# A change to a kernel

A Trainium2 kernel in raw Bass. Each change is traced through the code before it is run; then its result is given, and at the end why.

## The inputs

From the reference program:

~~~python
kernel_name = 'mk_adaln_ffn_d2_seqx_r8_70a462'
~~~

The reference program's inputs, by name, type and shape:

~~~text
x: float32 [128, 32, 256]
itok_B_1_198: int32 [128]
itok_Bx257_0_4111: int32 [128, 257]
itok_B_37_3939: int32 [128]
L0_cond_weights: float32 [200, 32, 32]
L0_ffn_gate_weight: float32 [8, 256]
L0_ffn_gate_lora_A: float32 [16, 256]
L0_ffn_gate_lora_B: float32 [8, 16]
L0_ffn_gate_up_proj: float32 [8, 256, 256]
L0_ffn_down_proj: float32 [8, 128, 256]
L0_ffn_gup_lora_A: float32 [8, 16, 256]
L0_ffn_gup_lora_B: float32 [8, 256, 16]
L0_ffn_down_lora_A: float32 [8, 16, 128]
L0_ffn_down_lora_B: float32 [8, 256, 16]
L1_cond_Wq: float32 [256, 256]
L1_cond_Wk: float32 [128, 256]
L1_cond_Wv: float32 [128, 256]
L1_cond_Wo: float32 [256, 256]
L1_cond_q_norm_scale: float32 [32]
L1_cond_k_norm_scale: float32 [32]
L1_cond_k_blocks: float32 [4112, 4, 16, 32]
L1_cond_v_blocks: float32 [4112, 4, 16, 32]
L1_ffn_w_router: float32 [2, 256]
L1_ffn_w_fc: float32 [2, 1024, 256]
L1_ffn_w_proj: float32 [2, 256, 1024]
~~~

## The kernel

This version passes the check below. Parts that the changes do not touch are left out, as marked.

~~~python
from contextlib import ExitStack
import numpy as np
import concourse.bass as bass
from concourse import mybir
from concourse.alu_op_type import AluOpType as ALU
F32 = mybir.dt.float32
I32 = mybir.dt.int32
ACT = mybir.ActivationFunctionType
AX = mybir.AxisListType
P = 128
B, T, D = 128, 32, 256
NT = B * T // P
BT = P // T
NX = 5
E0, I0, R0 = 8, 128, 16
E1, H1 = 2, 1024
N0 = (2 * B * T + E0 * (P - 1)) // P + 1
N1 = (B * T + E1 * (P - 1)) // P
H, G, HD = 8, 4, 32
KW = G * HD
BLK, NBLK, NPHYS = 16, 257, 4112
WIN = 128
NR = 11
NE = 3
QR = 4
KR = (WIN + T + QR - 1) // QR + 1
NK = QR * KR
OFF = WIN + QR - 2
KP = 64 + KR
RING = 8
KV_LAG = 10
NG = B // 8
NH = H + G
RW = D + 2
QK = NH * HD
SCALE = 256.0 ** -0.5
EPS = 1e-6
BIG = 65536.0
TWO_PI = 2 * np.pi
# ... lines 40 to 42 left out
def constants():
    at, cols, n = {}, [], 0
    p = np.arange(P)
    def put(name, a):
        nonlocal n
        a = np.broadcast_to(np.asarray(a, np.float32), (P, np.shape(a)[-1]))
        at[name] = (n, n + a.shape[1])
        cols.append(a)
        n += a.shape[1]
# ... lines 52 to 64 left out
    put("quad", np.tile(np.arange(QR), NR)[None, :])
# ... lines 66 to 73 left out
    def __init__(self, eng, sem):
        self.eng, self.sem, self.base, self.n = eng, sem, 0, 0
    def mark(self, ins):
        self.n += 1
        ins.then_inc(self.sem, 1)
    def join(self):
        self.eng.wait_ge(self.sem, self.base + self.n)
    def link(self, ins):
        self.mark(ins)
        self.join()
    def enter(self, k, per_round):
        self.start = self.base + self.n
        self.base, self.n, self.per_round = self.start + k * per_round, 0, per_round
    def leave(self, rounds):
        assert self.n == self.per_round, (self.n, self.per_round)
        self.base, self.n = self.start + rounds * self.per_round, 0
class Step:
    def __init__(self, s, r, q, n, unroll, full):
        self.s, self.r, self.q, self.n, self.unroll, self.full = s, r, q, n, unroll, full
    def has(self, off):
        return self.full or 0 <= self.s + off < self.n
    def slot(self, off=0):
        return (self.q + off) % self.unroll
    def turn(self, off=0):
        return self.r + (self.q + off) // self.unroll
def skewed(eng, n, unroll, lead, lag, chain=None, per_round=0):
    rounds = (n - lead - lag) // unroll
    for s in range(-lead, lag):
        yield Step(s, s // unroll, s % unroll, n, unroll, False)
    with eng.Fori(0, rounds) as k:
        if chain:
            chain.enter(k, per_round)
        for u in range(lag, lag + unroll):
            yield Step(k * unroll + u, k + u // unroll, u % unroll, n, unroll, True)
        if chain:
            chain.leave(rounds)
    for s in range(lag + rounds * unroll, n + lag):
        yield Step(s, s // unroll, s % unroll, n, unroll, False)
def unrolled(n, unroll, lead, lag):
    for s in range(-lead, n + lag):
        yield Step(s, s // unroll, s % unroll, n, unroll, False)
def wait(eng, sem, value):
    if isinstance(value, int):
        if value <= 0:
            return
    else:
        assert value.min_val >= 1, value.min_val
    eng.wait_ge(sem, value)
def col(ap, i, n=1):
    return ap[:, bass.ds(i, n)]
def build(nc, at, x, kv_lens, table, cond, consts, cond_w, gate_t, gate_a, gate_bt, gup, down, gup_a, gup_bt,
          down_a, down_bt, wqkv, wo, norm_scale, cache, router1, fc, proj, out):
    with ExitStack() as ctx:
        def sb(name, shape, dt=F32):
            return ctx.enter_context(nc.sbuf_tensor(name, shape, dt))
        def dram(name, shape, dt=F32):
            return nc.dram_tensor(name, shape, dt, kind="Internal").ap()
        def sem(name):
            return ctx.enter_context(nc.semaphore(name))
        def sems(name, n):
            return [sem(f"{name}{i}") for i in range(n)]
        bank = [ctx.enter_context(nc.psum_tensor(f"bank{i}", [P, 512], F32)) for i in range(8)]
# ... lines 136 to 142 left out
        rows = sb("rows", [P, NT * RW])
# ... lines 144 to 147 left out
        work = sb("work", [P, 10240])
        wqkv_sb = sb("wqkv_sb", [P, 2 * 512])
# ... lines 150 to 163 left out
        guard = sb("guard", [P, 2])
# ... lines 165 to 176 left out
        def c(name):
            a, b = at[name]
            return cst[:, a:b]
        ident = c("ident")
# ... lines 181 to 240 left out
        kv = [kvring[:, k * 1024:k * 1024 + 1024] for k in range(RING)]
        sc = [work[:, 8192 + k * 2 * NK:8192 + (k + 1) * 2 * NK] for k in range(2)]
        pr = [work[:, 8848 + k * 2 * NK:8848 + (k + 1) * 2 * NK] for k in range(2)]
        mn, sm, ri = ([work[:, 9504 + k * 8 + j * 4:9506 + k * 8 + j * 4] for j in range(2)] for k in range(3))
        pn = [work[:, k * 1024:k * 1024 + 1024] for k in range(4)]
        pen = [work[:, 4096 + k * 168:4096 + k * 168 + NK] for k in range(4)]
        kt = [work[:, 4800 + k * 2 * NK:4800 + (k + 1) * 2 * NK] for k in range(2)]
        pt = [wqkv_sb[0:KP, k * 512:k * 512 + 512] for k in range(2)]
        ot = [route[:, 1280 + k * 256:1536 + k * 256] for k in range(2)]
        qb = [cosine[:, k * 256:k * 256 + 256] for k in range(2)]
        junk = [sine[:, k * 256:k * 256 + 256] for k in range(2)]
        wdiff = wr1[:, 0:D]
        kbank, sbank, tbank, vbank = bank[0], [bank[1:3], bank[3:5]], bank[5], bank[6:8]
        s4_in = sems("kv_rows_in", RING)
        s4_qb = sems("att_q_in", 2)
        s4_pen = sems("att_penalty_in", 4)
        s4_rr = sem("att_ranks_read")
# ... lines 258 to 295 left out
        onehot0, onehot1 = route[:, 1024:1280], route[:, 1024:1024 + 2 * E1]
        def stage3_drained(eng):
            eng.wait_ge(s3_tq, NT)
            for k in range(4):
                eng.wait_ge(s3_st[k], 16 * NT // 4)
                eng.wait_ge(s3_sc[k], 16 * NT // 4)
        @block.sync
        def _(sp):
# ... lines 304 to 317 left out
            def store_y(g):
                sp.wait_ge(s1_yc, BT * g + BT)
                sp.dma_start(y_dram.rearrange("(i p) d -> p i d", p=P)[:, BT * g:BT * g + BT, :],
                             rows[:, BT * g * RW:(BT * g + BT) * RW].rearrange("p (i d) -> p i d", d=RW)[:, :, 0:D]).then_inc(s_yst, 16)
# ... lines 322 to 326 left out
            for g in range(NT // BT - 2, NT // BT):
                store_y(g)
            sp.dma_start(wqkv_sb[:], wqkv).then_inc(s_w, 16)
            sp.dma_start(wo_sb[:], wo).then_inc(s_w, 16)
            sp.dma_start(nscale[:], norm_scale).then_inc(s_w, 16)
# ... lines 332 to 351 left out
            for b in range(B):
                if b % BT == 0:
                    tile = b // BT
                    wait(sp, s4_s, BT * (tile - 1))
                    sp.dma_start(qb[tile % 2], qt[:, tile * 256:tile * 256 + 256]).then_inc(s4_qb[tile % 2], 16)
                offset = nc.s_assert_within(sp.value_load(offset_i[0:1, b:b + 1]), 0, OFF,
                                            skip_runtime_bounds_check_because="offsets lie in the table")
                wait(sp, s4_ttr, 2 * (b - 3))
                sp.dma_start(pen[b % 4], c("window")[:, bass.ds(offset, NK)]).then_inc(s4_pen[b % 4], 16)
            def fc_weights(tile):
                expert = nc.s_assert_within(sp.value_load(te1[0:1, tile:tile + 1]), 0, E1 - 1,
                                            skip_runtime_bounds_check_because="tile experts are clamped")
                wait(sp, s6_f, 2 * tile - 2)
                sp.dma_start(fc_s[tile % 2], fc[:, bass.ds(expert * 2048, 2048)]).then_inc(s6_fc[tile % 2], 16)
# ... lines 366 to 379 left out
        def _(pool):
            def gather(dst, src, index, done, bound=None):
                kw = {} if bound is None else {"bounds_check": bound, "oob_is_err": False}
                pool.indirect_dma_start(dst, None, src, bass.IndirectOffsetOnAxis(ap=index, axis=0), **kw).then_inc(done, 16)
            def scatter(dst, src, index, done, bound=None):
                kw = {} if bound is None else {"bounds_check": bound, "oob_is_err": False}
                pool.indirect_dma_start(dst, bass.IndirectOffsetOnAxis(ap=index, axis=0), src, None, **kw).then_inc(done, 16)
            pool.wait_ge(s_cond, 16)
            gather(cw_buffer, cond_w.rearrange("s c d -> s (c d)"), cond_i[:, 0:1], s_cwg)
            def stage_blocks(k):
                gather(block_buffer, cache_blocks, entry_i[:, k:k + 1], s_stg)
            def copy_blocks(k):
                pool.wait_ge(s_stg, 16 * (k + 1))
                pool.dma_start(copies_blocks[k], block_buffer).then_inc(s_stw, 16)
# ... lines 394 to 419 left out
            def cached(i):
                wait(pool, s4_pv, 2 * (i - RING + 1))
                gather(kv[i % RING], cache_quads, read_i[:, i:i + 1], s4_in[i % RING], NPHYS * BLK // QR - 1)
            def written(i):
                pool.wait_ge(s4_in[i % RING], 32 * (i // RING) + 16)
                gather(kv[i % RING], copies_quads, read_i[:, B // 2 + i:B // 2 + i + 1], s4_in[i % RING], NE * B * BLK // QR - 1)
            for k in range(4):
# ... lines 427 to 444 left out
            pool.wait_ge(s_zw1, 16)
            def scatter_tile(i):
                pool.wait_ge(s_slot, i // 2 + 2)
                pool.wait_ge(s4_wc, i + 1)
                scatter(slots1, rows[:, i * RW:i * RW + RW], slot_i[:, 2 * NT + i:2 * NT + i + 1], s_sc1)
            stage3_drained(pool)
# ... lines 451 to 453 left out
            for s in range(B + 20):
                i = s // 2 - 3 + RING
                if s % 2 == 0 and RING <= i < B // 2:
                    cached(i)
                if s % 2 == 1 and RING <= i - 1 < B // 2:
                    wait(pool, s4_pv, min(s - 4, B))
                    written(i - 1)
                if s % 8 in (6, 0) and s >= 22:
                    wait(pool, s4_tp, min(s - 2, B))
                    scatter_tile(2 * ((s - 22) // 8) + (s % 8 == 0))
# ... lines 464 to 466 left out
            for i in range(-2, N1):
                m = i + 2
                if m < N1:
                    pool.wait_ge(s6_in[m % 4], 16 * (m // 4) + 16)
                    wait(pool, s6_e, m - 3)
                    wait(pool, s6_st[m % 2], 16 * (m // 2 - 1))
                    pool.tensor_copy(meta[m % 4].bitcast(I32), ys[m % 4][:, D:RW].bitcast(I32)).then_inc(s6_m, 1)
                if 0 <= i + 1 < N1:
                    pool.wait_ge(s6_m, i + 2)
# ... lines 476 to 481 left out
        def _(act):
            ch = Chain(act, s_ac)
            for st in unrolled(NT, 4, 2, 1):
                if st.has(2):
                    tile = st.s + 2
                    act.wait_ge(s1_y, tile + 1)
                    act.activation(col(rows, tile * RW, D), bank[tile % 2][:, 0:D], ACT.Copy).then_inc(s1_yc, 1)
                if st.has(0):
                    act.wait_ge(s1_yt, st.s + 1)
# ... lines 491 to 513 left out
            for st in skewed(act, N0, 4, 3, 5):
# ... lines 515 to 519 left out
                if st.has(-3):
                    q = st.slot(-3) % 2
                    act.wait_ge(s2_ta, st.s - 2)
                    wait(act, s2_d, st.s - 4)
                    act.activation(hat[q], bank[4 + q][:, 0:P], ACT.Copy).then_inc(s2_tac, 1)
            act.wait_ge(s_ang, 1)
            act.activation(sine[:], sine[:], ACT.Sin).then_inc(s_rope, 1)
            act.activation(cosine[:], cosine[:], ACT.Sin).then_inc(s_rope, 1)
            for st in skewed(act, NT, 4, 2, 6):
                if st.has(1):
                    q = st.slot(1) % 2
                    act.wait_ge(s3_t, st.s + 2)
                    wait(act, s3_q, st.s)
                    act.activation(x1t[q], bank[q][:, 0:D], ACT.Copy).then_inc(s3_tc, 1)
                if st.has(-1):
                    q = st.slot(-1)
# ... lines 536 to 538 left out
                if st.has(-5):
                    act.wait_ge(s3_tq, st.s - 4)
                    act.activation(col(qt, (st.s - 5) * 2 * P, 2 * P).rearrange("p (b h t) -> p h b t", b=BT, h=2),
                                   bank[4 + st.slot(-5) % 2][:, 0:2 * P].rearrange("p (h b t) -> p h b t", h=2, b=BT),
                                   ACT.Copy, scale=-SCALE).then_inc(s3_tqc, 1)
                if st.has(-2):
                    q = st.slot(-2)
                    act.wait_ge(s3_q, st.s - 1)
                    wait(act, s3_sc[q], 16 * st.turn(-2))
                    act.activation(qkv[q][:, QK:512], pbank[q][:, QK:512], ACT.Copy).then_inc(s3_v, 1)
                    act.wait_ge(s3_ms, st.s - 1)
                    wait(act, s3_xn, st.s - 3)
                    act.activation(sd[q % 2], ms[q % 2], ACT.Sqrt, bias=c("eps"), scale=1.0 / HD).then_inc(s3_sd, 1)
            stage3_drained(act)
            for st in skewed(act, B, 8, 5, 12):
                if st.has(-3):
                    q = st.slot(-3) % 2
                    act.wait_ge(s4_tp, st.s - 2)
                    wait(act, s4_pv, st.s - 4)
                    act.activation(pt[q], tbank[0:KP, :], ACT.Copy).then_inc(s4_tpc, 1)
                if st.q % 4 == 3 and st.has(-7):
                    tile, t = 2 * st.turn(-7) + st.slot(-7) // 4, st.slot(-7) // 4
                    act.wait_ge(s4_pv, BT * (tile + 1))
                    act.activation(ot[t], vbank[t][:, 0:D], ACT.Copy).then_inc(s4_oc, 1)
                if st.q % 4 == 1 and st.has(-9):
                    tile, t = 2 * st.turn(-9) + st.slot(-9) // 4, st.slot(-9) // 4
                    act.wait_ge(s4_w, tile + 1)
                    act.activation(col(rows, tile * RW, D), vbank[t][:, D:2 * D], ACT.Copy).then_inc(s4_wc, 1)
                if st.has(2):
                    q = st.slot(2) % 2
                    act.wait_ge(s4_ttr, 2 * (st.s + 3))
                    wait(act, s4_pn, st.s + 1)
                    for g in range(2):
                        act.activation(pr[q][:, g * NK:g * NK + NK], sc[q][:, g * NK:g * NK + NK], ACT.Exp,
                                       bias=mn[q][:, g:g + 1], scale=-1.0, accum_out=sm[q][:, g:g + 1]).then_inc(s4_ex, 1)
            for st in skewed(act, 2 * N1, 8, 3, 2):
                if st.q % 2 == 1 and st.has(3):
                    tile, tile_slot, t = 4 * st.turn(3) + st.slot(3) // 2, st.slot(3) // 2, st.slot(3) // 2 % 2
                    act.wait_ge(s6_t, tile + 1)
                    wait(act, s6_f, 2 * tile - 2)
                    act.activation(yst[t], bank[7 * t][:, 0:D], ACT.Copy).then_inc(s6_tc, 1)
                    act.wait_ge(s6_m, tile + 1)
                    wait(act, s6_w, tile - 1)
                    act.activation(ew[t], meta[tile_slot][:, 1:2], ACT.Exp).then_inc(s6_e, 1)
                if st.has(2):
                    h = st.s + 2
                    act.wait_ge(s6_f, h + 1)
                    wait(act, s6_l, h - 1)
                    act.activation(half[st.slot(2) % 2], bank[1 + st.slot(2) % 2][:, :], ACT.Copy, scale=0.5).then_inc(s6_h, 1)
                    act.wait_ge(s6_l, h + 1)
                    wait(act, s6_p, h - 1)
                    act.activation(av[st.slot(2) % 2], lk[st.slot(2) % 2], ACT.Square).then_inc(s6_a, 1)
        @block.tensor
        def _(pe):
# ... lines 593 to 598 left out
            pe.wait_ge(s_diag, 1)
            pe.matmul(bank[6][:, :], c("ones"), diag, start=True, stop=True).then_inc(s_er, 1)
            pe.wait_ge(s1_bd, 16 * BT)
            pe.wait_ge(s_gatec, 1)
# ... lines 603 to 631 left out
            def fold(e):
                wait(pe, s_foldc, 2 * (e - 1))
                for h in range(2):
                    pe.matmul(bank[e % 2][:, h * 256:h * 256 + 256], lora_gup_a[:, e * D + h * P:e * D + h * P + P],
                              lora_gup_b[:, e * 256:e * 256 + 256], start=True, stop=True)
                pe.matmul(bank[2 + e % 2][:, 0:D], lora_down_a[:, e * I0:e * I0 + I0],
                          lora_down_b[:, e * D:e * D + D], start=True, stop=True).then_inc(s_fold, 1)
# ... lines 639 to 664 left out
            def turn_indices():
                pe.wait_ge(s_turn, 1)
                pe.wait_ge(s2_tac, N0)
                pe.transpose(bank[4][:, P:2 * P], dest_b, ident)
                for w in range(2):
                    pe.matmul(bank[4][:, 2 * P + w * B // 2:2 * P + (w + 1) * B // 2], in_pair[w], c("couple"), start=True, stop=True)
                pe.matmul(bank[4][:, 3 * P:4 * P], c("ones"), offset_diag, start=True, stop=True).then_inc(s_turned, 1)
                pe.wait_ge(s_idx, 1)
            pe.wait_ge(s_te0, 1)
            pe.wait_ge(s_folded, 2 * E0)
            def expert_of(te, tile, n):
                v = pe.value_load(te[0:1, bass.ds(tile, 1)])
                return nc.s_assert_within(v, 0, n - 1, skip_runtime_bounds_check_because="tile experts are clamped")
# ... lines 678 to 735 left out
            def group_ranks(g):
                pe.wait_ge(s_oh, g + 2)
                pe.matmul(kbank[:, 448:448 + 2 * E1], c("before"), onehot1, start=True, stop=False)
                pe.matmul(kbank[:, 448 + E1:448 + 2 * E1], c("ones"), onehot1[:, 0:E1], start=False, stop=True)
                for i in range(2):
                    mm = pe.matmul(kbank[:, 464:464 + E1], c("ones"), onehot1[:, i * E1:i * E1 + E1],
                                   start=(i == 0), stop=(i == 1))
                mm.then_inc(s_rank, 1)
            for st in skewed(pe, B, 16, 4, 19):
                if st.q % 2 == 0 and st.has(4):
                    q, pair = st.slot(4), 8 * st.turn(4) + st.slot(4) // 2
                    pe.wait_ge(s4_in[q // 2], 32 * st.turn(4) + 32)
                    wait(pe, s4_ktc, pair)
                    if st.q % 8 == 4 and st.has(-20):
                        pe.wait_ge(s4_rr, 2 * st.turn(-20) + st.slot(-20) // 8 + 1)
                    if st.q % 8 == 2 and st.has(-18):
                        group_ranks(2 * st.turn(-18) + st.slot(-18) // 8)
                    for r in range(QR):
                        mm = pe.transpose(kbank[:, r * KP:r * KP + KP], kv[q // 2][0:KP, r * 256:r * 256 + KW], ident[0:KP, 0:KP])
                    mm.then_inc(s4_kt, 1)
                elif st.q % 8 == 2 and st.has(-18):
                    pe.wait_ge(s4_ktc, B // 2)
                    pe.wait_ge(s4_rr, (st.s - 18) // 8)
                    group_ranks((st.s - 18) // 8)
                if st.has(3):
                    q, set_ = st.slot(3), st.slot(3) % 2
                    t, tile, pair = q // 4 % 2, 4 * st.turn(3) + q // 4, 8 * st.turn(3) + q // 2
                    pe.wait_ge(s4_ktc, pair + 1)
                    if q % 4 == 0:
                        pe.wait_ge(s4_qb[t], 16 * (2 * st.turn(3) + q // 8) + 16)
                    wait(pe, s4_ttr, 2 * (st.s + 2))
                    for g in range(G):
                        p0 = HD * g
                        mm = pe.matmul(sbank[set_][g // 2][64 * (g % 2):64 * (g % 2) + 64, 0:NK],
                                       qb[t][p0:p0 + HD, q % 4 * 64:q % 4 * 64 + 64],
                                       kt[q // 2 % 2][p0:p0 + HD, (q % 2) * NK:(q % 2) * NK + NK], start=True, stop=True)
                    mm.then_inc(s4_s, 1)
                if st.q % 4 == 0 and st.has(-8):
                    tile, t = 4 * st.turn(-8) + st.slot(-8) // 4, st.slot(-8) // 4 % 2
# ... lines 775 to 779 left out
                if st.has(-2):
                    q, couple = st.slot(-2), st.slot(-2) // 2 % 4
                    pe.wait_ge(s4_pn, st.s - q % 2)
                    wait(pe, s4_tpc, st.s - 2)
                    if st.has(-3):
                        wait(pe, s4_pv, st.s - 3)
                    if st.has(-3) and st.slot(-3) % 4 == 0:
                        wait(pe, s4_wc, 4 * st.turn(-3) + st.slot(-3) // 4 - 1)
                    for r in range(QR):
                        mm = pe.transpose(tbank[0:KP, r * P:r * P + P],
                                          pn[couple][:, (q % 2) * 512 + r * P:(q % 2) * 512 + r * P + KP], ident)
                    mm.then_inc(s4_tp, 1)
                if st.has(-3):
                    q, t, tile = st.slot(-3), st.slot(-3) // 4 % 2, 4 * st.turn(-3) + st.slot(-3) // 4
                    if not st.has(-2):
                        pe.wait_ge(s4_tpc, st.s - 2)
                        pe.wait_ge(s4_pv, st.s - 3)
                    for r in range(QR):
                        for g in range(2):
                            for j in range(2):
                                p0, k0 = HD * (2 * ((q + j) % 2) + g), 64 * j
                                mm = pe.matmul(vbank[t][p0:p0 + HD, 0:D].rearrange("p (h b t) -> p b h t", h=2, b=BT)[:, q % 4 - q % 2 + j, :, :],
                                               kv[q // 2][k0:k0 + KR, r * 256 + KW + p0:r * 256 + KW + p0 + HD],
                                               pt[q % 2][k0:k0 + KR, r * P + 64 * g:r * P + 64 * g + 64], start=(r == 0), stop=(r == QR - 1))
                    mm.then_inc(s4_pv, 1)
            pe.wait_ge(s_exp1, 16)
            pe.wait_ge(s_slot, NG + 2)
# ... lines 807 to 838 left out
        def _(dve):
# ... lines 840 to 874 left out
            def logit_rows(g):
                dve.wait_ge(s1_lt, g + 1)
                wait(dve, s1_lg, g - 1)
                dve.tensor_copy(lt[g % 2], bank[4][0:E0, :]).then_inc(s1_ltc, 1)
            def logits(g):
                dve.wait_ge(s1_lg, g + 1)
                dve.tensor_copy(logit0[:, g * BT * E0:(g + 1) * BT * E0], bank[5][:, 0:BT * E0]).then_inc(s1_lgc, 1)
            def by_expert(ap, n):
                return ap.rearrange("p (i e) -> p i e", e=n)
            buf = [route[:, 256 * k:256 * k + 256] for k in range(9)]
            b_eq, b_first, b_rest, b_second, _, b_incl, b_slot, b_prod, b_small = buf
            def best(logits, onehot, top, a, b):
                n = b - a
                by = lambda ap: by_expert(ap[:, a * E0:b * E0], E0)
                rev = c("rev8")[:, None, :].broadcast_to([P, n, E0])
                spread_top = lambda ap: ap[:, a:b, None].broadcast_to([P, n, E0])
                link(dve.tensor_reduce(top[:, a:b], by(logits), AX.X, ALU.max))
                link(dve.tensor_tensor(by(b_eq), by(logits), spread_top(top), ALU.is_equal))
                link(dve.tensor_tensor(by(b_eq), by(b_eq), rev, ALU.mult))
                link(dve.tensor_reduce(b_small[:, 96 + a:96 + b], by(b_eq), AX.X, ALU.max))
                link(dve.tensor_tensor(by(onehot), rev, spread_top(b_small[:, 96:128]), ALU.is_equal))
            def top_two(a, b):
                dve.wait_ge(s1_lgc, b // BT)
                part = lambda ap: ap[:, a * E0:b * E0]
                best(logit0[:], b_first, b_small[:, 0:32], a, b)
                link(dve.scalar_tensor_tensor(out=part(b_rest), in0=part(b_first), scalar=-1e30, in1=part(logit0[:]),
                                              op0=ALU.mult, op1=ALU.add))
                best(b_rest, b_second, b_small[:, 32:64], a, b)
                return dve.tensor_tensor(part(onehot0), part(b_first), part(b_second), ALU.add)
# ... lines 904 to 906 left out
            def match_blocks(a, b):
                for k in range(a, b):
                    ins = dve.scalar_tensor_tensor(out=match[:, k * NE * B:(k + 1) * NE * B], in0=entry_rows,
                                                   scalar=blocks[:, k:k + 1], in1=c("entry"), op0=ALU.is_equal, op1=ALU.mult)
                link(ins)
            def owners(a, b):
                link(dve.tensor_reduce(owner[:, a:b], match[:, a * NE * B:b * NE * B].rearrange("p (k e) -> p k e", k=b - a),
                                       AX.X, ALU.max))
# ... lines 915 to 959 left out
                ins = dve.tensor_tensor_scan(incl[:, :, e], c("ones")[:, 0:NT], total[:, :, e], 0.0, ALU.mult, ALU.add)
# ... lines 961 to 965 left out
            link(dve.tensor_tensor_scan(end, c("ones")[:, 0:E0], nt, 0.0, ALU.mult, ALU.add))
# ... lines 967 to 1011 left out
            def wrapped(a, part):
                if part in (0, 2):
                    bound, step, op = (float(np.pi), -TWO_PI, ALU.is_gt) if part == 0 else (float(-np.pi), TWO_PI, ALU.is_lt)
                    return dve.tensor_scalar(turns, a[:], bound, step, op, ALU.mult)
                if part in (1, 3):
                    return dve.tensor_tensor(a[:], a[:], turns, ALU.add)
                return dve.tensor_scalar(a[:], a[:], 3.1415925, -3.1415925, ALU.min, ALU.max)
# ... lines 1019 to 1123 left out
            for st in skewed(dve, NT, 4, 3, 7, ch, 16):
# ... lines 1125 to 1147 left out
                if st.has(3):
                    wait(dve, s3_t, st.s)
                    wait(dve, s3_st[qc], 16 * st.turn(3))
                    dve.scalar_tensor_tensor(out=x1s[qc], in0=og[qc][1], scalar=col(weight, tile + NT), in1=x1a,
                                             op0=ALU.mult, op1=ALU.add).then_inc(s3_c, 1)
                if st.has(-3):
# ... lines 1154 to 1160 left out
                    wait(dve, s3_tq, st.s - 6)
                    wait(dve, s3_sc[q4], 16 * st.turn(-3))
                    lo, hi = (lambda ap: ap.rearrange("p (h w f) -> p h w f", h=NH, w=2)[:, :, 0, :],
                              lambda ap: ap.rearrange("p (h w f) -> p h w f", h=NH, w=2)[:, :, 1, :])
# ... lines 1165 to 1173 left out
            for st in skewed(dve, B, 8, 4, 19, ch, 6):
                if st.has(1):
                    q = st.slot(1) % 2
                    dve.wait_ge(s4_ex, 2 * (st.s + 2))
                    dve.reciprocal(ri[q], sm[q]).then_inc(s4_ri, 1)
                if st.q % 2 == 0 and st.has(4):
                    pair, k = 4 * st.turn(4) + st.slot(4) // 2, st.slot(4) // 2 % 2
                    dve.wait_ge(s4_kt, pair + 1)
                    wait(dve, s4_s, 2 * pair - 2)
                    for j in range(2):
                        ins = dve.tensor_copy(kt[k][:, j * NK:j * NK + NK].rearrange("p (q r) -> p r q", r=QR),
                                              kbank[:, 0:QR * KP].rearrange("p (r x) -> p r x", r=QR)[:, :, 64 * j:64 * j + KR])
                    ins.then_inc(s4_ktc, 1)
                if st.q == 2 and st.has(-18):
                    g = st.turn(-18)
                    dve.wait_ge(s_rank, g + 2)
                    ranks1 = by_expert(kbank[:, 448:448 + 2 * E1], E1)
                    link(dve.tensor_tensor(by_expert(placed, E1), ranks1, counts[:, None, :].broadcast_to([P, 2, E1]), ALU.add))
                    dve.tensor_tensor(counts, counts, kbank[:, 464:464 + E1], ALU.add).then_inc(s4_rr, 1)
# ... lines 1193 to 1196 left out
                    link(dve.tensor_tensor(where, where, at1, ALU.subtract))
                    dve.tensor_copy(col(slot_i, 2 * NT + g * 2, 2), where).then_inc(s_slot, 1)
                if st.has(1):
                    q = st.slot(1) % 2
                    dve.wait_ge(s4_ri, st.s + 2)
                    couple, x = st.slot(1) // 2 % 4, 64 * q
                    if q == 0:
                        wait(dve, s4_tp, st.s - 5)
                    for g in range(2):
                        ins = dve.tensor_scalar(
                            pn[couple][:, (g + q) % 2 * 512:(g + q) % 2 * 512 + 512].rearrange("p (r x) -> p r x", r=QR)[:, :, x:x + KR],
                            pr[q][:, g * NK:g * NK + NK].rearrange("p (q r) -> p r q", r=QR), ri[q][:, g:g + 1], None, ALU.mult)
                    ins.then_inc(s4_pn, 1)
                if st.q % 4 == 3 and st.has(-11):
                    tile = 2 * st.turn(-11) + st.slot(-11) // 4
                    dve.wait_ge(s4_wc, tile + 1)
                    ch.mark(dve.scalar_tensor_tensor(out=junk[st.slot(-11) // 4], in0=col(rows, tile * RW, D), scalar=1.0, in1=wdiff,
                                                     op0=ALU.mult, op1=ALU.mult, accum_out=col(margins, tile)))
                if st.q == 0 and st.has(-16):
                    g = st.turn(-16)
# ... lines 1217 to 1223 left out
                if st.has(3):
                    q = st.slot(3) % 2
                    wait(dve, s4_ex, 2 * (st.s + 2))
                    dve.wait_ge(s4_s, st.s + 4)
                    dve.wait_ge(s4_pen[st.slot(3) % 4], 16 * (2 * st.turn(3) + st.slot(3) // 4) + 16)
                    dve.memset(guard[:, q:q + 1], 0.0)
                    for g in range(2):
                        dve.tensor_tensor_reduce(sc[q][:, g * NK:g * NK + NK], sbank[q][g][:, 0:NK], pen[st.slot(3) % 4],
                                                 1.0, 3e38, ALU.add, ALU.min, mn[q][:, g:g + 1]).then_inc(s4_ttr, 1)
# ... lines 1233 to 1235 left out
            for st in skewed(dve, 2 * N1, 4, 3, 4, ch, 2):
# ... lines 1237 to 1241 left out
                if st.q % 2 == 0 and st.has(0):
                    t, tile = st.q // 2, 2 * st.r + st.q // 2
                    dve.wait_ge(s6_e, tile + 1)
                    link(dve.tensor_scalar(wt[t], ew[t], 1.0, None, ALU.add))
                    dve.reciprocal(wt[t], wt[t]).then_inc(s6_w, 1)
                if st.q % 2 == 1 and st.has(0):
                    t, tile = st.q // 2, 2 * st.r + st.q // 2
# ... lines 1249 to 1254 left out
def kernel(**inputs):
# ... lines 1256 to 1258 left out
    def halves(w):
        return w.reshape(-1, P, w.shape[-1]).transpose(1, 0, 2).reshape(P, -1)
    consts, at = constants()
# ... lines 1262 to 1292 left out
    args = [nc.dram_tensor(f"in_{k}", v.shape, mybir.dt.from_np(v.dtype), kind="ExternalInput").ap()
            for k, v in arrays.items()]
    out = nc.dram_tensor("out_x", (B * T, D), F32, kind="ExternalOutput").ap()
# ... lines 1296 to 1298 left out
def norm_rows(q_scale, k_scale):
    row = np.concatenate([np.tile(q_scale, H), np.tile(k_scale, G)])
    return np.broadcast_to(row[None, :], (P, QK))
~~~

## The check

Each version is built for the chip and then run in the instruction-level simulator with its race detector on. The run must end, and the outputs must be finite and agree with the reference within bounds. A version can fail by a data race, a semaphore race, a deadlock, NaN or inf, wrong values, a read of memory that it has not written, or a refusal by the build. The simulator fills memory that was never written with NaN and refuses most reads of bytes that still belong to an earlier tile. The race detector takes semaphore waits and drains, with what follows from them, as order. Queue order serves between TensorE's matmuls and transposes, except in the row-tile case below; on another engine it does not order a compute instruction's write after an earlier compute instruction's read, whatever the distance. It also counts as data races, when nothing orders them, two engines on one PSUM bank and 32-partition quadrant, reads included; two matmuls from different row tiles of one tiling mode into one bank and quadrant; and two Pool instructions in which different Q7 cores both read or both write the same 16 partitions, the cores being counted from each operand's start partition. A wait on an engine's compute instruction covers its earlier compute instructions. Most reads of SBUF or PSUM bytes last written under another tensor's name are refused, padding included.

## Change 1, to the kernel above

~~~diff
--- before.py
+++ after.py
@@ -239,18 +239,19 @@
             "normed", "roped", "q_turned", "q_turned_copied"))
         pbank = [bank[2], bank[3], bank[6], bank[7]]
         kv = [kvring[:, k * 1024:k * 1024 + 1024] for k in range(RING)]
-        sc = [work[:, 8192 + k * 2 * NK:8192 + (k + 1) * 2 * NK] for k in range(2)]
-        pr = [work[:, 8848 + k * 2 * NK:8848 + (k + 1) * 2 * NK] for k in range(2)]
-        mn, sm, ri = ([work[:, 9504 + k * 8 + j * 4:9506 + k * 8 + j * 4] for j in range(2)] for k in range(3))
+        sc = [work[:, 5456 + k * 2 * NK:5456 + (k + 1) * 2 * NK] for k in range(4)]
+        pr = [work[:, 6768 + k * 2 * NK:6768 + (k + 1) * 2 * NK] for k in range(4)]
+        mn, sm, ri = ([work[:, 8080 + k * 8 + j * 4:8084 + k * 8 + j * 4] for j in range(2)] for k in range(3))
         pn = [work[:, k * 1024:k * 1024 + 1024] for k in range(4)]
         pen = [work[:, 4096 + k * 168:4096 + k * 168 + NK] for k in range(4)]
         kt = [work[:, 4800 + k * 2 * NK:4800 + (k + 1) * 2 * NK] for k in range(2)]
-        pt = [wqkv_sb[0:KP, k * 512:k * 512 + 512] for k in range(2)]
+        pt = [work[0:KP, 8192 + k * 512:8704 + k * 512] for k in range(4)]
         ot = [route[:, 1280 + k * 256:1536 + k * 256] for k in range(2)]
         qb = [cosine[:, k * 256:k * 256 + 256] for k in range(2)]
         junk = [sine[:, k * 256:k * 256 + 256] for k in range(2)]
         wdiff = wr1[:, 0:D]
-        kbank, sbank, tbank, vbank = bank[0], [bank[1:3], bank[3:5]], bank[5], bank[6:8]
+        kbank, sbank, tbank, rbank, vbank = bank[0], bank[1:3], bank[3:5], bank[5], bank[6:8]
+        NC = B // 2
         s4_in = sems("kv_rows_in", RING)
         s4_qb = sems("att_q_in", 2)
         s4_pen = sems("att_penalty_in", 4)
@@ -352,7 +353,7 @@
             for b in range(B):
                 if b % BT == 0:
                     tile = b // BT
-                    wait(sp, s4_s, BT * (tile - 1))
+                    wait(sp, s4_s, 2 * (tile - 1))
                     sp.dma_start(qb[tile % 2], qt[:, tile * 256:tile * 256 + 256]).then_inc(s4_qb[tile % 2], 16)
                 offset = nc.s_assert_within(sp.value_load(offset_i[0:1, b:b + 1]), 0, OFF,
                                             skip_runtime_bounds_check_because="offsets lie in the table")
@@ -451,16 +452,15 @@
             pool.wait_ge(s3_tqc, NT)
             for i in range(RING):
                 written(i)
-            for s in range(B + 20):
-                i = s // 2 - 3 + RING
-                if s % 2 == 0 and RING <= i < B // 2:
-                    cached(i)
-                if s % 2 == 1 and RING <= i - 1 < B // 2:
-                    wait(pool, s4_pv, min(s - 4, B))
-                    written(i - 1)
-                if s % 8 in (6, 0) and s >= 22:
-                    wait(pool, s4_tp, min(s - 2, B))
-                    scatter_tile(2 * ((s - 22) // 8) + (s % 8 == 0))
+            for s in range(4, NC + 12):
+                if s + 4 < NC:
+                    cached(s + 4)
+                if RING <= s + 3 < NC:
+                    pool.wait_ge(s4_kt, s + 2)
+                    written(s + 3)
+                if s >= 14 and s % 4 in (2, 3):
+                    wait(pool, s4_s, min(s + 2, NC))
+                    scatter_tile(2 * ((s - 14) // 4) + s % 4 - 2)
             for k in range(4):
                 pool.wait_ge(s3_st[k], 16 * NT // 4)
             token = lambda i: meta[i % 4][:, 0:1].bitcast(I32)
@@ -550,27 +550,33 @@
                     wait(act, s3_xn, st.s - 3)
                     act.activation(sd[q % 2], ms[q % 2], ACT.Sqrt, bias=c("eps"), scale=1.0 / HD).then_inc(s3_sd, 1)
             stage3_drained(act)
-            for st in skewed(act, B, 8, 5, 12):
-                if st.has(-3):
-                    q = st.slot(-3) % 2
-                    act.wait_ge(s4_tp, st.s - 2)
-                    wait(act, s4_pv, st.s - 4)
-                    act.activation(pt[q], tbank[0:KP, :], ACT.Copy).then_inc(s4_tpc, 1)
-                if st.q % 4 == 3 and st.has(-7):
-                    tile, t = 2 * st.turn(-7) + st.slot(-7) // 4, st.slot(-7) // 4
+            def exponentials(st, q):
+                k = 2 * (st.slot() % 2) + q
+                act.wait_ge(s4_ttr, 4 * st.s + 2 * q + 2)
+                if q == 0:
+                    wait(act, s4_pn, st.s - 1)
+                for g in range(2):
+                    act.activation(pr[k][:, g * NK:g * NK + NK], sc[k][:, g * NK:g * NK + NK], ACT.Exp,
+                                   bias=mn[k // 2][:, 2 * q + g:2 * q + g + 1], scale=-1.0,
+                                   accum_out=sm[k // 2][:, 2 * q + g:2 * q + g + 1]).then_inc(s4_ex, 1)
+            for st in skewed(act, NC, 8, 1, 8):
+                if st.q % 2 == 1 and st.has(-5):
+                    tile, t = 4 * st.turn(-5) + st.slot(-5) // 2, st.slot(-5) // 2 % 2
                     act.wait_ge(s4_pv, BT * (tile + 1))
                     act.activation(ot[t], vbank[t][:, 0:D], ACT.Copy).then_inc(s4_oc, 1)
-                if st.q % 4 == 1 and st.has(-9):
-                    tile, t = 2 * st.turn(-9) + st.slot(-9) // 4, st.slot(-9) // 4
+                if st.has(0):
+                    exponentials(st, 0)
+                if st.has(-2):
+                    wait(act, s4_pv, 2 * st.s - 6)
+                    for q in range(2):
+                        act.wait_ge(s4_tp, 2 * st.s - 3 + q)
+                        act.activation(pt[2 * (st.slot(-2) % 2) + q], tbank[q][0:KP, :], ACT.Copy).then_inc(s4_tpc, 1)
+                if st.has(0):
+                    exponentials(st, 1)
+                if st.q % 2 == 0 and st.has(-6):
+                    tile, t = 4 * st.turn(-6) + st.slot(-6) // 2, st.slot(-6) // 2 % 2
                     act.wait_ge(s4_w, tile + 1)
                     act.activation(col(rows, tile * RW, D), vbank[t][:, D:2 * D], ACT.Copy).then_inc(s4_wc, 1)
-                if st.has(2):
-                    q = st.slot(2) % 2
-                    act.wait_ge(s4_ttr, 2 * (st.s + 3))
-                    wait(act, s4_pn, st.s + 1)
-                    for g in range(2):
-                        act.activation(pr[q][:, g * NK:g * NK + NK], sc[q][:, g * NK:g * NK + NK], ACT.Exp,
-                                       bias=mn[q][:, g:g + 1], scale=-1.0, accum_out=sm[q][:, g:g + 1]).then_inc(s4_ex, 1)
             for st in skewed(act, 2 * N1, 8, 3, 2):
                 if st.q % 2 == 1 and st.has(3):
                     tile, tile_slot, t = 4 * st.turn(3) + st.slot(3) // 2, st.slot(3) // 2, st.slot(3) // 2 % 2
@@ -735,73 +741,78 @@
             pe.wait_ge(s3_tqc, NT)
             def group_ranks(g):
                 pe.wait_ge(s_oh, g + 2)
-                pe.matmul(kbank[:, 448:448 + 2 * E1], c("before"), onehot1, start=True, stop=False)
-                pe.matmul(kbank[:, 448 + E1:448 + 2 * E1], c("ones"), onehot1[:, 0:E1], start=False, stop=True)
+                wait(pe, s4_rr, g)
+                pe.matmul(rbank[:, 0:2 * E1], c("before"), onehot1, start=True, stop=False)
+                pe.matmul(rbank[:, E1:2 * E1], c("ones"), onehot1[:, 0:E1], start=False, stop=True)
                 for i in range(2):
-                    mm = pe.matmul(kbank[:, 464:464 + E1], c("ones"), onehot1[:, i * E1:i * E1 + E1],
+                    mm = pe.matmul(rbank[:, 16:16 + E1], c("ones"), onehot1[:, i * E1:i * E1 + E1],
                                    start=(i == 0), stop=(i == 1))
                 mm.then_inc(s_rank, 1)
-            for st in skewed(pe, B, 16, 4, 19):
-                if st.q % 2 == 0 and st.has(4):
-                    q, pair = st.slot(4), 8 * st.turn(4) + st.slot(4) // 2
-                    pe.wait_ge(s4_in[q // 2], 32 * st.turn(4) + 32)
-                    wait(pe, s4_ktc, pair)
-                    if st.q % 8 == 4 and st.has(-20):
-                        pe.wait_ge(s4_rr, 2 * st.turn(-20) + st.slot(-20) // 8 + 1)
-                    if st.q % 8 == 2 and st.has(-18):
-                        group_ranks(2 * st.turn(-18) + st.slot(-18) // 8)
+            for st in skewed(pe, NC, 8, 1, 13):
+                if st.has(1):
+                    q = st.slot(1)
+                    pe.wait_ge(s4_in[q], 32 * st.turn(1) + 32)
+                    wait(pe, s4_ktc, st.s + 1)
                     for r in range(QR):
-                        mm = pe.transpose(kbank[:, r * KP:r * KP + KP], kv[q // 2][0:KP, r * 256:r * 256 + KW], ident[0:KP, 0:KP])
+                        mm = pe.transpose(kbank[:, r * KP:r * KP + KP], kv[q][0:KP, r * 256:r * 256 + KW], ident[0:KP, 0:KP])
                     mm.then_inc(s4_kt, 1)
-                elif st.q % 8 == 2 and st.has(-18):
-                    pe.wait_ge(s4_ktc, B // 2)
-                    pe.wait_ge(s4_rr, (st.s - 18) // 8)
-                    group_ranks((st.s - 18) // 8)
-                if st.has(3):
-                    q, set_ = st.slot(3), st.slot(3) % 2
-                    t, tile, pair = q // 4 % 2, 4 * st.turn(3) + q // 4, 8 * st.turn(3) + q // 2
-                    pe.wait_ge(s4_ktc, pair + 1)
-                    if q % 4 == 0:
-                        pe.wait_ge(s4_qb[t], 16 * (2 * st.turn(3) + q // 8) + 16)
-                    wait(pe, s4_ttr, 2 * (st.s + 2))
-                    for g in range(G):
-                        p0 = HD * g
-                        mm = pe.matmul(sbank[set_][g // 2][64 * (g % 2):64 * (g % 2) + 64, 0:NK],
-                                       qb[t][p0:p0 + HD, q % 4 * 64:q % 4 * 64 + 64],
-                                       kt[q // 2 % 2][p0:p0 + HD, (q % 2) * NK:(q % 2) * NK + NK], start=True, stop=True)
-                    mm.then_inc(s4_s, 1)
-                if st.q % 4 == 0 and st.has(-8):
-                    tile, t = 4 * st.turn(-8) + st.slot(-8) // 4, st.slot(-8) // 4 % 2
+                if st.q % 4 == 0 and st.has(-12):
+                    group_ranks(2 * st.turn(-12) + st.slot(-12) // 4)
+                if st.q % 2 == 0 and st.has(-6):
+                    tile, t = 4 * st.turn(-6) + st.slot(-6) // 2, st.slot(-6) // 2 % 2
                     pe.wait_ge(s4_oc, tile + 1)
                     for h in range(2):
                         mm = pe.matmul(vbank[t][:, D:2 * D], ot[t][:, h * P:h * P + P], wo_sb[:, h * D:h * D + D],
                                        start=(h == 0), stop=(h == 1))
                     mm.then_inc(s4_w, 1)
                 if st.has(-2):
-                    q, couple = st.slot(-2), st.slot(-2) // 2 % 4
-                    pe.wait_ge(s4_pn, st.s - q % 2)
-                    wait(pe, s4_tpc, st.s - 2)
+                    pe.wait_ge(s4_pn, st.s - 1)
                     if st.has(-3):
-                        wait(pe, s4_pv, st.s - 3)
-                    if st.has(-3) and st.slot(-3) % 4 == 0:
-                        wait(pe, s4_wc, 4 * st.turn(-3) + st.slot(-3) // 4 - 1)
-                    for r in range(QR):
-                        mm = pe.transpose(tbank[0:KP, r * P:r * P + P],
-                                          pn[couple][:, (q % 2) * 512 + r * P:(q % 2) * 512 + r * P + KP], ident)
-                    mm.then_inc(s4_tp, 1)
-                if st.has(-3):
-                    q, t, tile = st.slot(-3), st.slot(-3) // 4 % 2, 4 * st.turn(-3) + st.slot(-3) // 4
-                    if not st.has(-2):
-                        pe.wait_ge(s4_tpc, st.s - 2)
-                        pe.wait_ge(s4_pv, st.s - 3)
+                        wait(pe, s4_pv, 2 * st.s - 6)
+                    if st.has(-3) and st.slot(-3) % 2 == 0:
+                        wait(pe, s4_wc, 4 * st.turn(-3) + st.slot(-3) // 2 - 1)
+                    for q in range(2):
+                        wait(pe, s4_tpc, 2 * st.s - 5 + q)
+                        for r in range(QR):
+                            mm = pe.transpose(tbank[q][0:KP, r * P:r * P + P],
+                                              pn[st.slot(-2) % 4][:, q * 512 + r * P:q * 512 + r * P + KP], ident)
+                        mm.then_inc(s4_tp, 1)
+                def values(st, q):
+                    n, x = st.slot(-3), st.slot(-3) % 2
+                    t = n // 2 % 2
                     for r in range(QR):
                         for g in range(2):
                             for j in range(2):
                                 p0, k0 = HD * (2 * ((q + j) % 2) + g), 64 * j
-                                mm = pe.matmul(vbank[t][p0:p0 + HD, 0:D].rearrange("p (h b t) -> p b h t", h=2, b=BT)[:, q % 4 - q % 2 + j, :, :],
-                                               kv[q // 2][k0:k0 + KR, r * 256 + KW + p0:r * 256 + KW + p0 + HD],
-                                               pt[q % 2][k0:k0 + KR, r * P + 64 * g:r * P + 64 * g + 64], start=(r == 0), stop=(r == QR - 1))
+                                mm = pe.matmul(vbank[t][p0:p0 + HD, 0:D].rearrange("p (h b t) -> p b h t", h=2, b=BT)[:, 2 * x + j, :, :],
+                                               kv[n][k0:k0 + KR, r * 256 + KW + p0:r * 256 + KW + p0 + HD],
+                                               pt[2 * x + q][k0:k0 + KR, r * P + 64 * g:r * P + 64 * g + 64], start=(r == 0), stop=(r == QR - 1))
                     mm.then_inc(s4_pv, 1)
+                if st.has(-3):
+                    if not st.has(-2):
+                        pe.wait_ge(s4_tpc, 2 * st.s - 4)
+                        pe.wait_ge(s4_pv, 2 * st.s - 6)
+                    values(st, 0)
+                if st.has(1):
+                    n, x = st.slot(1), st.slot(1) % 2
+                    t = n // 2 % 2
+                    pe.wait_ge(s4_ktc, st.s + 2)
+                    if x == 0:
+                        pe.wait_ge(s4_qb[t], 16 * (2 * st.turn(1) + n // 4) + 16)
+                    wait(pe, s4_ttr, 4 * (st.s + 1))
+                    for q in range(2):
+                        if q == 1 and st.has(-3):
+                            pe.wait_ge(s4_pv, 2 * st.s - 5)
+                        for g in range(G):
+                            p0 = HD * g
+                            mm = pe.matmul(sbank[g // 2][64 * (g % 2):64 * (g % 2) + 64, q * NK:q * NK + NK],
+                                           qb[t][p0:p0 + HD, (2 * x + q) * 64:(2 * x + q) * 64 + 64],
+                                           kt[x][p0:p0 + HD, q * NK:q * NK + NK], start=True, stop=True)
+                    mm.then_inc(s4_s, 1)
+                if st.has(-3):
+                    if not st.has(1):
+                        pe.wait_ge(s4_pv, 2 * st.s - 5)
+                    values(st, 1)
             pe.wait_ge(s_exp1, 16)
             pe.wait_ge(s_slot, NG + 2)
             for st in unrolled(2 * N1, 8, 4, 4):
@@ -1171,49 +1182,43 @@
             margins = b_small[:, 0:NT]
             link(dve.tensor_tensor(wdiff, wr1[:, D:2 * D], wr1[:, 0:D], ALU.subtract))
             link(dve.memset(counts, 0.0))
-            for st in skewed(dve, B, 8, 4, 19, ch, 6):
+            for st in skewed(dve, NC, 8, 1, 14, ch, 4 + 2 * 4):
+                x = st.q % 2
+                if st.has(0):
+                    dve.wait_ge(s4_s, st.s + 1)
+                    wait(dve, s4_ex, 4 * (st.s - 1))
+                    for q in range(2):
+                        k = 2 * x + q
+                        dve.wait_ge(s4_pen[k], 16 * (4 * st.r + st.q // 2) + 16)
+                        dve.memset(guard[:, q:q + 1], 0.0)
+                        for g in range(2):
+                            dve.tensor_tensor_reduce(sc[k][:, g * NK:g * NK + NK], sbank[g][:, q * NK:q * NK + NK], pen[k],
+                                                     1.0, 3e38, ALU.add, ALU.min, mn[x][:, 2 * q + g:2 * q + g + 1]).then_inc(s4_ttr, 1)
                 if st.has(1):
-                    q = st.slot(1) % 2
-                    dve.wait_ge(s4_ex, 2 * (st.s + 2))
-                    dve.reciprocal(ri[q], sm[q]).then_inc(s4_ri, 1)
-                if st.q % 2 == 0 and st.has(4):
-                    pair, k = 4 * st.turn(4) + st.slot(4) // 2, st.slot(4) // 2 % 2
-                    dve.wait_ge(s4_kt, pair + 1)
-                    wait(dve, s4_s, 2 * pair - 2)
+                    dve.wait_ge(s4_kt, st.s + 2)
                     for j in range(2):
-                        ins = dve.tensor_copy(kt[k][:, j * NK:j * NK + NK].rearrange("p (q r) -> p r q", r=QR),
+                        ins = dve.tensor_copy(kt[st.slot(1) % 2][:, j * NK:j * NK + NK].rearrange("p (q r) -> p r q", r=QR),
                                               kbank[:, 0:QR * KP].rearrange("p (r x) -> p r x", r=QR)[:, :, 64 * j:64 * j + KR])
                     ins.then_inc(s4_ktc, 1)
-                if st.q == 2 and st.has(-18):
-                    g = st.turn(-18)
+                if st.q % 4 == 1 and st.has(-13):
+                    g = 2 * st.turn(-13) + st.slot(-13) // 4
                     dve.wait_ge(s_rank, g + 2)
-                    ranks1 = by_expert(kbank[:, 448:448 + 2 * E1], E1)
+                    ranks1 = by_expert(rbank[:, 0:2 * E1], E1)
                     link(dve.tensor_tensor(by_expert(placed, E1), ranks1, counts[:, None, :].broadcast_to([P, 2, E1]), ALU.add))
-                    dve.tensor_tensor(counts, counts, kbank[:, 464:464 + E1], ALU.add).then_inc(s4_rr, 1)
+                    dve.tensor_tensor(counts, counts, rbank[:, 16:16 + E1], ALU.add).then_inc(s4_rr, 1)
                     link(dve.tensor_tensor(placed, placed, onehot1, ALU.mult))
                     at0, at1 = by_expert(placed, E1)[:, :, 0], by_expert(placed, E1)[:, :, 1]
                     link(dve.scalar_tensor_tensor(out=where, in0=by_expert(onehot1, E1)[:, :, 1], scalar=float(N1 * P - 1),
                                                   in1=at0, op0=ALU.mult, op1=ALU.add))
                     link(dve.tensor_tensor(where, where, at1, ALU.subtract))
                     dve.tensor_copy(col(slot_i, 2 * NT + g * 2, 2), where).then_inc(s_slot, 1)
-                if st.has(1):
-                    q = st.slot(1) % 2
-                    dve.wait_ge(s4_ri, st.s + 2)
-                    couple, x = st.slot(1) // 2 % 4, 64 * q
-                    if q == 0:
-                        wait(dve, s4_tp, st.s - 5)
-                    for g in range(2):
-                        ins = dve.tensor_scalar(
-                            pn[couple][:, (g + q) % 2 * 512:(g + q) % 2 * 512 + 512].rearrange("p (r x) -> p r x", r=QR)[:, :, x:x + KR],
-                            pr[q][:, g * NK:g * NK + NK].rearrange("p (q r) -> p r q", r=QR), ri[q][:, g:g + 1], None, ALU.mult)
-                    ins.then_inc(s4_pn, 1)
+                if st.q % 2 == 0 and st.has(-8):
+                    tile, t = 4 * st.turn(-8) + st.slot(-8) // 2, st.slot(-8) // 2 % 2
+                    dve.wait_ge(s4_wc, tile + 1)
+                    ch.mark(dve.scalar_tensor_tensor(out=junk[t], in0=col(rows, tile * RW, D), scalar=1.0, in1=wdiff,
+                                                     op0=ALU.mult, op1=ALU.mult, accum_out=col(margins, tile)))
                 if st.q % 4 == 3 and st.has(-11):
-                    tile = 2 * st.turn(-11) + st.slot(-11) // 4
-                    dve.wait_ge(s4_wc, tile + 1)
-                    ch.mark(dve.scalar_tensor_tensor(out=junk[st.slot(-11) // 4], in0=col(rows, tile * RW, D), scalar=1.0, in1=wdiff,
-                                                     op0=ALU.mult, op1=ALU.mult, accum_out=col(margins, tile)))
-                if st.q == 0 and st.has(-16):
-                    g = st.turn(-16)
+                    g = 2 * st.turn(-11) + st.slot(-11) // 4
                     oh1 = by_expert(onehot1, E1)
                     margin = col(margins, g * 2, 2)
                     ch.join()
@@ -1221,15 +1226,19 @@
                                              scalar=-1.0, in1=margin, op0=ALU.mult, op1=ALU.min)
                     dve.tensor_scalar(oh1[:, :, 0], margin, 0.0, None, ALU.is_le)
                     dve.tensor_scalar(oh1[:, :, 1], margin, 0.0, None, ALU.is_gt).then_inc(s_oh, 1)
-                if st.has(3):
-                    q = st.slot(3) % 2
-                    wait(dve, s4_ex, 2 * (st.s + 2))
-                    dve.wait_ge(s4_s, st.s + 4)
-                    dve.wait_ge(s4_pen[st.slot(3) % 4], 16 * (2 * st.turn(3) + st.slot(3) // 4) + 16)
-                    dve.memset(guard[:, q:q + 1], 0.0)
-                    for g in range(2):
-                        dve.tensor_tensor_reduce(sc[q][:, g * NK:g * NK + NK], sbank[q][g][:, 0:NK], pen[st.slot(3) % 4],
-                                                 1.0, 3e38, ALU.add, ALU.min, mn[q][:, g:g + 1]).then_inc(s4_ttr, 1)
+                if st.has(-1):
+                    n, y = st.slot(-1), st.slot(-1) % 2
+                    dve.wait_ge(s4_ex, 4 * st.s)
+                    dve.reciprocal(ri[y], sm[y]).then_inc(s4_ri, 1)
+                    wait(dve, s4_tp, 2 * st.s - 8)
+                    dve.wait_ge(s4_ri, st.s)
+                    for q in range(2):
+                        for g in range(2):
+                            ins = dve.tensor_scalar(
+                                pn[n % 4][:, (g + q) % 2 * 512:(g + q) % 2 * 512 + 512].rearrange("p (r x) -> p r x", r=QR)[:, :, 64 * q:64 * q + KR],
+                                pr[2 * y + q][:, g * NK:g * NK + NK].rearrange("p (q r) -> p r q", r=QR),
+                                ri[y][:, 2 * q + g:2 * q + g + 1], None, ALU.mult)
+                    ins.then_inc(s4_pn, 1)
             dve.wait_ge(s_slot, NG + 1)
             link(dve.tensor_scalar(b_small[:, 56:57], counts[:, 0:1], 1.0 / P, None, ALU.mult))
             dve.tensor_scalar(te1[:], c("tileno"), b_small[:, 56:57], None, ALU.is_ge).then_inc(s_slot, 1)
~~~

### Trace

1. The hunks.
- Buffers: `sc`, `pr` four deep, `mn/sm/ri` four columns wide, `pt` four deep inside `work`; `sbank` = banks 1–2, `tbank` = 3–4, `rbank` = 5; `NC` = 64.
- SP: `qb` load waits `s4_s >= 2*(tile-1)`.
- Pool: loop per pair; `written` waits `s4_kt`, `scatter_tile` waits `s4_s`.
- ACT, PE, DVE: attention loops stepped per pair, unroll 8; ranks move to `rbank`.

2. Layout. KR = 41, NK = 164, KP = 105. `kt` ends at 4800+656 = 5456; `sc` spans 5456..6768, `pr` 6768..8080, `mn/sm/ri` 8080..8104, `pt` 8192..10240. All disjoint and inside `work`. A score bank holds 2·164 = 328 columns, under 512. `pn` keeps its place; `pt` is fully written by the ACT copy before any read. The stage-3 users of `work` are left out; ACT runs `stage3_drained` before its first `pt` write.

3. Counts per pair p: `s4_kt`, `s4_ktc`, `s4_s`, `s4_pn`, `s4_ri` add 1; `s4_tp`, `s4_tpc`, `s4_pv` add 2; `s4_ttr`, `s4_ex` add 4. Pool's unchanged `s4_pv >= 2*(i-RING+1)` still means pair i−8 finished. SP's `s4_ttr >= 2*(b-3)` still means batch b−4 reduced. `qb` of tile 2 waits `s4_s >= 2`, pairs 0 and 1, the readers of tile 0.

4. Symbolic waits need a minimum of 1. PE loop starts at s = 13, ACT at 8, DVE at 14; the smallest values are ACT `2*s-6` = 10 and PE `group_ranks` g: at s = 16, q = 0, r = 2, turn(−12) = 2+(−12//8) = 0, slot = 4, g = 1, so `wait(pe, s4_rr, g)` has minimum 1; g = 0 falls at s = 12 in the prologue and is skipped. The `s4_wc` wait at s = 13: q = 5, r = 1, slot(−3) = 2, value 4+1−1 = 4. Chain count per eight DVE steps: four `ch.mark`, two rank blocks of four `link`s, 12 = `4 + 2*4`. DVE rounds = 49//8 = 6, last index 61+1 < 64; PE rounds 6, last s = 60; ACT rounds 6, last s = 55.

5. `kbank`. PE step s transposes pair s+1 after `s4_ktc >= s+1` (pair s copied). DVE copies after `s4_kt >= s+2`. The dropped DVE wait on `s4_s` before rewriting `kt[(s+1)%2]`: pair s−1 read it; `dve.wait_ge(s4_s, st.s + 1)` earlier in the same step covers it. At s = −1 nothing precedes.

6. `sbank`, now single. Scores of pair s+1 wait `s4_ttr >= 4*(s+1)`, all reductions of pair s. The reductions wait `s4_s >= s+1`. Could q = 0 and q = 1 matmuls collide? g = 0 writes bank 1 partitions 0–63 from row tile 0, g = 1 partitions 64–127 from row tile 32; both q use the same row tile per region. Across pairs the `s4_ttr` wait orders them. Each matmul has start and stop; the Trainium skill, PSUM, says `first_mm` clears bits and leaves data, so q = 0 scores survive.

7. `sc`, `mn`, `pr`, `sm`, `ri`. DVE writes pair s after `s4_ex >= 4*(s-1)`, the exponentials of pair s−2. ACT writes `pr`, `sm` of pair s after `s4_pn >= s-1`: pair s−2 normalised, which follows its reciprocal through `s4_ri`. `ri[y]` rewrite at DVE step s against the read at step s−2 (pair s−3): the wait `s4_ex >= 4s` includes ACT step s−1, which waited `s4_pn >= s-2`, pair s−3. Ordered. `pn[n%4]` of pair s−1 waits `s4_tp >= 2s-8`, pair s−5 transposed.

8. `tbank`, `pt`. PE transposes pair s−2, q, after `s4_tpc >= 2s-5+q`: copy q of pair s−3 has count 2(s−3)+q+1, equal. ACT waits `s4_tp >= 2s-3+q`, matching, and `s4_pv >= 2s-6`, pair s−4 having read that `pt` slot. `values(st,0)` reads `pt[2x]` in both j; `values(st,1)` reads `pt[2x+1]`; the wait for q = 1, `2s-4`, covers both copies of pair s−3, and the tail branch repeats it at s = 66.

9. `vbank` row tiles. In `values(q=0)` j = 0 (row tile 0) writes quadrants 0, 1 and j = 1 (row tile 64) writes 2, 3; q = 1 swaps them. These need a semaphore. `s4_pv >= 2s-5` is q = 0 of pair s−3; it is waited inside the scores when `has(1)`, otherwise directly. q = 0 of pair s−3 follows q = 1 of pair s−4 through `s4_pv >= 2s-6`. Each accumulation group closes inside one call, one group per quadrant. The `wo` matmul of tile τ (step 2τ+6) waits `s4_oc`, which followed `s4_pv >= 4(τ+1)`. Tile τ+2 starts in the same bank at step 2τ+7 after `s4_wc >= τ+1`: pair 2τ+4 gives tile τ+2, minus 1. Closed by that wait.

10. Deadlock trace. PE step s needs `s4_pn >= s-1` (end of DVE s−1), `s4_tpc` from ACT s−1, `s4_ktc >= s+2` and `s4_ttr` from DVE s. DVE s needs `s4_s >= s+1` (PE s−1), `s4_kt >= s+2` (start of PE s), `s4_ex >= 4s` (ACT s−1). ACT s needs `s4_ttr` (DVE s start), `s4_tp` (PE s, before the scores), `s4_w` at even s (PE s early). `s4_oc` for PE 2τ+6 comes at the start of ACT 2τ+5, needing pair 2τ+1's values from PE 2τ+4. `s4_wc` for PE 2τ+7 comes from the end of ACT 2τ+6. No cycle among the three.

11. Pool. `cached(s+4)` waits `s4_pv >= 2(s-3)`, pair s−4, PE step s−1. `written(s+3)` waits `s4_kt >= s+2`, PE step s, which needs pair s+1 from pool step s−2. PE needs pair s+3 at step s+2. `scatter_tile` at s = 14 waits `s4_s >= 16` (PE step 14, pair 15, written at pool step 12) and `s_slot >= 2` (DVE step 13). Scatters run s = 14..75, tiles 0..31. `s4_in` reuse: `cached` follows the PE wait of the prior round via `s4_pv`; `written` waits `+16` first.

12. Ranks. Margins of tiles 2g, 2g+1 at DVE steps 4g+8, 4g+10; one-hot at 4g+11 after `ch.join()`; PE at 4g+12; DVE at 4g+13. `rbank` rewrite waits `s4_rr >= g`, the last bank read of group g−1. `onehot1` rewrite at 4g+15 against DVE reads at 4g+13: the linked `scalar_tensor_tensor` is the last reader; PE's read is covered by `s_rank`. `junk[t]` rewrite four steps later: a join lies between (marks 8, 12 with joins at 11; 10, 14 likewise). `where` rewrite against the `tensor_copy` of the prior group: the first `link` of the next block covers it. `placed` written by the unlinked neighbour? `counts` update is read four steps later, after the following `link`. First use of bank 5 on PE follows `s3_tqc >= NT`; banks 3–4 follow it or the `s4_pn` chain. The last group, g = 15, falls at PE 72 < 77 and DVE 73 < 78.

13. `guard` memsets carry no increment, but the next write of a column, at step s+1, follows `s4_s >= s+2`, whose scores waited on `s4_ttr` of step s, later DVE instructions. Ordered.

14. Weighing. No traced place fails. The riskiest new access is the single-buffered `sbank` together with the row-tile swap in `vbank`, closed by `wait(pe, s4_ttr, 4 * (st.s + 1))` and `pe.wait_ge(s4_pv, 2 * st.s - 5)`. The remaining exposure is the reuse of `work` against stage-3 lines that are left out. The version is expected to pass.

Verdict before the run: it passes the check (chance of passing: 80 in 100).

### Result

The version passed the check. It also gave the right result on a Trainium2 chip.

## Why change 1 passed

A near version failed with a data race:

~~~text
PsumBankConflict: PSUM bank conflict (core 0): PE WRITE(bank6) and the earlier PE WRITE(bank6) both use PSUM bank 6, partitions 64-95, and nothing orders them: the earlier instruction is PE instruction #957 and engine PE is only synchronized with PE instructions through #935. PSUM collision: two Tensor Engine matmuls from different row tiles (stationary operands at SBUF partitions 64 and 0, tiling mode 64x32) write the same PSUM bank quadrant (partitions 64-95 and 64-95) without ordering. The PE array runs different row tiles of one tiling mode concurrently; on trn2 this is NRT error 1004 (PSUM_COLLISION) at 4 or more fp32 columns per matmul and silently wrong sums at 1-2 columns.
[cut]
~~~

From that version to this one:

~~~diff
--- before.py
+++ after.py
@@ -768,4 +768,6 @@
                 if st.has(-2):
                     pe.wait_ge(s4_pn, st.s - 1)
+                    if st.has(-3):
+                        wait(pe, s4_pv, 2 * st.s - 6)
                     if st.has(-3) and st.slot(-3) % 2 == 0:
                         wait(pe, s4_wc, 4 * st.turn(-3) + st.slot(-3) // 2 - 1)
@@ -790,4 +792,5 @@
                     if not st.has(-2):
                         pe.wait_ge(s4_tpc, 2 * st.s - 4)
+                        pe.wait_ge(s4_pv, 2 * st.s - 6)
                     values(st, 0)
                 if st.has(1):
@@ -799,4 +802,6 @@
                     wait(pe, s4_ttr, 4 * (st.s + 1))
                     for q in range(2):
+                        if q == 1 and st.has(-3):
+                            pe.wait_ge(s4_pv, 2 * st.s - 5)
                         for g in range(G):
                             p0 = HD * g
~~~

The riskiest place is `vbank`. In `values`, `p0 = HD * (2 * ((q + j) % 2) + g)` and `k0 = 64 * j`. For q = 0, row tile 0 writes partitions 0–63 and row tile 64 writes 64–127. For q = 1 they swap.

The Trainium skill's PSUM page says different row tiles may not write one bank at once and that software must order them. The message states the same rule, so PE queue order is not enough.

The message names bank 6, partitions 64–95. That is the first matmul of `values(st, 1)` (g = 0, j = 0, p0 = 64, row tile 0) against the j = 1, g = 0 matmul of `values(st, 0)` (row tile 64). In the near version the waits between the two calls, `s4_ktc`, `s4_ttr` and, when `x == 0`, `s4_qb`, reach no further than the step's `kbank` transposes. The instruction numbers fit this: with #935 as the last `kbank` transpose, eight `tbank` transposes follow, and #957 is the 14th matmul of `values(st, 0)`, the one with r = 3, g = 0, j = 1. The passing version adds `pe.wait_ge(s4_pv, 2 * st.s - 5)`, the count after q = 0 of pair s−3: 2(s−3)+1.

The two `s4_pv >= 2 * st.s - 6` waits guard the reverse hand-over, q = 0 after q = 1 of pair s−4. Dropping those alone was not run; that conflict would first show on partitions 0–31.

The trace in hindsight. Step 9 decided it: it found the row-tile swap and named both `s4_pv` waits, and step 14 ranked `2 * st.s - 5` among the closing lines.

Step 4 is false in "the smallest values are ACT `2*s-6` = 10": `wait(act, s4_pn, st.s - 1)` is 7 at s = 8. That is still at least 1, so the conclusion holds.

Step 2 (stage-3 users of `work`), step 11 (`s_slot` before the first group) and step 12 (first use of banks 3–4) rested on left-out lines. The pass settles the step 14 doubt about reusing `work` as far as the check goes.

To carry over. When a change regroups matmuls that write one PSUM bank, tabulate row tile against quadrant for each consecutive call.
